# A change to a kernel

A Trainium2 kernel in Tile for eight cores. Each change is traced through the code before it is run; then its result is given, and at the end why.

## The inputs

From the reference program:

~~~python
kernel_name = 'mk_xattn_ffn_d1_seqx_r2_a79cbe'
~~~

The reference program's inputs, by name, type and shape, before any split over the cores:

~~~text
x: bfloat16 [16, 224, 512]
ctx_768: bfloat16 [16, 750, 384]
L0_xattn_Wq: bfloat16 [512, 512]
L0_xattn_bq: bfloat16 [512]
L0_xattn_Wk: bfloat16 [512, 384]
L0_xattn_bk: bfloat16 [512]
L0_xattn_Wv: bfloat16 [512, 384]
L0_xattn_bv: bfloat16 [512]
L0_xattn_Wo: bfloat16 [512, 512]
L0_xattn_bo: bfloat16 [512]
L0_ffn_w1: bfloat16 [8, 512, 256]
L0_ffn_b1: bfloat16 [8, 256]
L0_ffn_w2: bfloat16 [8, 256, 512]
L0_ffn_b2: bfloat16 [8, 512]
L0_ffn_centroids: bfloat16 [8, 512]
L0_ffn_w_route: bfloat16 [8, 512]
~~~

## The kernel

This version passes the check below.

~~~python
from concourse import mybir
from concourse.masks import make_identity
F32 = mybir.dt.float32
BF = mybir.dt.bfloat16
AF = mybir.ActivationFunctionType
ALU = mybir.AluOpType
CORES = 8
NB = 2
T = 224
TP = 112
D = 512
C = 384
KV = 750
JT = 125
NJ = 6
H = 16
E = 8
SCALE = 1.0 / (32.0 ** 0.5)
EPS = 1e-5
def input_shard_spec():
    s = ("core_a", "core_b", "hbm")
    return {"x": (s, None, None), "ctx_768": (s, None, None)}
def kernel(tc, ins, outs):
    nc = tc.nc
    ins = {k: v[tuple(slice(None) for _ in v.shape)] for k, v in ins.items()}
    out = outs[0][:, :, :]
    x, ctx = ins["x"], ins["ctx_768"]
    Wq, Wk, Wv, Wo = (ins["L0_xattn_W" + c] for c in "qkvo")
    bq, bk, bv, bo = (ins["L0_xattn_b" + c] for c in "qkvo")
    w1, b1, w2, b2 = (ins["L0_ffn_" + c] for c in ("w1", "b1", "w2", "b2"))
    cent, wroute = ins["L0_ffn_centroids"], ins["L0_ffn_w_route"]
    from contextlib import ExitStack
    with ExitStack() as es:
        cp = es.enter_context(tc.sbuf_pool(name="const", bufs=1))
        wk2 = es.enter_context(tc.sbuf_pool(name="work", bufs=2))
        pp = es.enter_context(tc.sbuf_pool(name="probs", bufs=6))
        ps_s = es.enter_context(tc.psum_pool(name="ps_s", bufs=2))
        ps_o = es.enter_context(tc.psum_pool(name="ps_o", bufs=1))
        ps_g = es.enter_context(tc.psum_pool(name="ps_g", bufs=3))
        def gen(shape, dt=F32):
            return ps_g.tile(shape, dt, name="gen", tag="gen")
        xt = [cp.tile([TP, 2, D], BF, name=f"x{b}") for b in range(NB)]
        small = cp.tile([28, 128], BF, name="small")
        rt = cp.tile([2 * E, D], BF, name="rt")
        bo_b = cp.tile([TP, D], BF, name="bo_b")
        b2p = cp.tile([128, D], BF, name="b2p")
        w1s = cp.tile([128, 4, E, 256], BF, name="w1s")
        w2s = cp.tile([128, 16, D], BF, name="w2s")
        WqT = cp.tile([128, 4, D], BF, name="WqT")
        WkT = cp.tile([128, 3, D], BF, name="WkT")
        WvT = cp.tile([128, 3, D], BF, name="WvT")
        WoT = cp.tile([128, 4, D], BF, name="WoT")
        ctxT = [cp.tile([128, 3, 752], BF, name=f"ctxT{b}") for b in range(NB)]
        for b in range(NB):
            nc.scalar.dma_start(out=xt[b][:], in_=x[b].rearrange("(t p) d -> p t d", p=TP))
        nc.gpsimd.dma_start(out=small[0:4, :], in_=bq.rearrange("(m p) -> m p", p=128))
        nc.gpsimd.dma_start(out=small[4:8, :], in_=bk.rearrange("(m p) -> m p", p=128))
        nc.gpsimd.dma_start(out=small[8:12, :], in_=bv.rearrange("(m p) -> m p", p=128))
        nc.gpsimd.dma_start(out=small[12:28, :], in_=b1.rearrange("e (h p) -> (e h) p", p=128))
        nc.gpsimd.dma_start(out=rt[0:E, :], in_=cent)
        nc.gpsimd.dma_start(out=rt[E:2 * E, :], in_=wroute)
        nc.gpsimd.dma_start(out=bo_b[:], in_=bo.rearrange("(o d) -> o d", o=1).to_broadcast([TP, D]))
        ctx_f = ctx.rearrange("b s c -> (b s) c")
        off = [0, 2]
        nc.sync.dma_start_transpose(out=WkT[:], in_=Wk)
        nc.sync.dma_start_transpose(out=ctxT[0][:], in_=ctx_f[0:752, :])
        nc.sync.dma_start_transpose(out=WqT[:], in_=Wq)
        nc.sync.dma_start_transpose(out=WvT[:], in_=Wv)
        nc.sync.dma_start_transpose(out=ctxT[1][:], in_=ctx_f[748:1500, :])
        nc.sync.dma_start_transpose(out=WoT[:], in_=Wo)
        ident = cp.tile([128, 128], BF, name="ident")
        make_identity(nc, ident[:])
        nc.gpsimd.memset(b2p[:], 0.0)
        nc.gpsimd.dma_start(out=b2p[0:E, :], in_=b2)
        for e in range(E):
            nc.gpsimd.dma_start(out=w1s[:, :, e, :], in_=w1[e].rearrange("(k p) h -> p k h", p=128))
        nc.gpsimd.dma_start(out=w2s[:], in_=w2.rearrange("e (h p) d -> p (e h) d", p=128))
        Vaug = [cp.tile([JT, NJ, H, 33], BF, name=f"V{b}") for b in range(NB)]
        for b in range(NB):
            nc.gpsimd.memset(Vaug[b][:, :, :, 32:33], 1.0)
        cols = cp.tile([128, 28], F32, name="cols")
        pt = gen([128, 28], BF)
        nc.tensor.transpose(pt[:], small[:], ident[:28, :28])
        nc.vector.tensor_copy(cols[:], pt[:])
        mhalf = cp.tile([128, 1], F32, name="mhalf")
        nc.gpsimd.memset(mhalf[:], -0.5)
        def rsqrt(ap, n):
            nc.gpsimd.tensor_tensor(ap, ap, mhalf[:n, :], ALU.pow)
        csq = cp.tile([E, D], F32, name="csq")
        cn = cp.tile([E, 1], F32, name="cn")
        nc.vector.tensor_tensor(csq[:], rt[0:E, :], rt[0:E, :], ALU.mult)
        nc.vector.reduce_sum(cn[:], csq[:], axis=mybir.AxisListType.X)
        nc.vector.tensor_scalar(cn[:], cn[:], 1e-24, None, ALU.max)
        rsqrt(cn[:], E)
        nc.vector.tensor_scalar(rt[0:E, :], rt[0:E, :], cn[:], None, ALU.mult)
        wr = cp.tile([128, 4, 16], BF, name="wr")
        pr = gen([128, 4, 16], BF)
        for k in range(4):
            nc.tensor.transpose(pr[:, k, :], rt[:, k * 128:(k + 1) * 128], ident[:16, :16])
        nc.vector.tensor_copy(wr[:], pr[:])
        def layernorm(src, dst, tag):
            st = wk2.tile([TP, 6], F32, name="st", tag="st" + tag)
            mv = wk2.tile([TP, 2], F32, name="mv", tag="mv" + tag)
            rs = wk2.tile([TP, 1], F32, name="rs", tag="rs" + tag)
            nc.vector.bn_stats(st[:], src)
            nc.vector.bn_aggr(mv[:], st[:])
            nc.vector.tensor_scalar(rs[:], mv[:, 1:2], EPS, None, ALU.add)
            rsqrt(rs[:], TP)
            nc.vector.tensor_scalar(dst, src, mv[:, 0:1], rs[:], ALU.subtract, ALU.mult)
            return mv, rs
        xb = [cp.tile([TP, 2, D], F32, name=f"xb{b}") for b in range(NB)]
        xnT = [cp.tile([128, 4, T], BF, name=f"xnT{b}") for b in range(NB)]
        QT = [cp.tile([128, 4, T], BF, name=f"QT{b}") for b in range(NB)]
        KT = [cp.tile([128, 4, KV], BF, name=f"KT{b}") for b in range(NB)]
        def transposes(src, dstT, t, n=4):
            p = gen([128, n, TP], BF)
            for k in range(n):
                nc.tensor.transpose(p[:, k, :], src[:, k * 128:(k + 1) * 128], ident[:TP, :TP])
            return p
        def ln1(b):
            for t in range(2):
                xn = wk2.tile([TP, D], BF, name="xn", tag="xn")
                layernorm(xt[b][:, t, :], xn[:], "1")
                p = transposes(xn, xnT[b], t)
                nc.vector.tensor_copy(xnT[b][:, :, t * TP:(t + 1) * TP], p[:])
                nc.gpsimd.tensor_tensor(xb[b][:, t, :], xt[b][:, t, :], bo_b[:], ALU.add)
        def qproj(b):
            for m2 in range(2):
                p = gen([128, 2, T])
                for i in range(2):
                    m = m2 * 2 + i
                    for k in range(4):
                        nc.tensor.matmul(p[:, i, :], lhsT=WqT[:, k, m * 128:(m + 1) * 128],
                                         rhs=xnT[b][:, k, :], start=(k == 0), stop=(k == 3))
                nc.vector.tensor_tensor(
                    QT[b][:, m2 * 2:m2 * 2 + 2, :], p[:],
                    cols[:, m2 * 2:m2 * 2 + 2].unsqueeze(2).to_broadcast([128, 2, T]), ALU.add)
        def kproj(b, g):
            for h in range(2):
                p = gen([128, 375])
                for k in range(3):
                    nc.tensor.matmul(p[:], lhsT=WkT[:, k, g * 128:(g + 1) * 128],
                                     rhs=ctxT[b][:, k, off[b] + h * 375:off[b] + (h + 1) * 375],
                                     start=(k == 0), stop=(k == 2))
                nc.vector.tensor_scalar(KT[b][:, g, h * 375:(h + 1) * 375], p[:],
                                        cols[:, 4 + g:5 + g], None, ALU.add)
        def vproj(b, j):
            p = gen([JT, D])
            for k in range(3):
                nc.tensor.matmul(p[:], lhsT=ctxT[b][:, k, off[b] + j * JT:off[b] + (j + 1) * JT],
                                 rhs=WvT[:, k, :], start=(k == 0), stop=(k == 2))
            nc.vector.tensor_copy(Vaug[b][:, j, :, 0:32], p[:].rearrange("p (h d) -> p h d", d=32))
        attn = [cp.tile([128, 2, D], BF, name=f"attn{b}") for b in range(NB)]
        def attention(b, g):
            o = ps_o.tile([128, 2, 4, 33], F32, name="o", tag="o")
            first = True
            for r in range(3):
                pts = []
                for half in range(2):
                    s = ps_s.tile([JT, 2, 512], F32, name="s", tag="s")
                    pts.append(s)
                for jj in range(2):
                    j = r * 2 + jj
                    for hh in range(4):
                        nc.tensor.matmul(pts[hh // 2][:, hh % 2, jj * T:(jj + 1) * T],
                                         lhsT=KT[b][32 * hh:32 * hh + 32, g, j * JT:(j + 1) * JT],
                                         rhs=QT[b][32 * hh:32 * hh + 32, g, :],
                                         start=True, stop=True)
                pbs = []
                for half in range(2):
                    pb = pp.tile([JT, 2, 2, T], BF, name="pb", tag="pb")
                    nc.scalar.activation(
                        pb[:], pts[half][:, :, 0:2 * T].rearrange("p h (j t) -> p h j t", t=T),
                        AF.Exp, scale=SCALE)
                    pbs.append(pb)
                for half in range(2):
                    for h2 in range(2):
                        hh = half * 2 + h2
                        for jj in range(2):
                            j = r * 2 + jj
                            for qt in range(2):
                                nc.tensor.matmul(o[:, qt, hh, :],
                                                 lhsT=pbs[half][:, h2, jj, qt * 96:qt * 96 + 128],
                                                 rhs=Vaug[b][:, j, g * 4 + hh, :],
                                                 start=first, stop=(j == NJ - 1), skip_group_check=True)
                                first = False
            rc = wk2.tile([128, 2, 4], F32, name="rc", tag="rc")
            nc.vector.reciprocal(rc[:], o[:, :, :, 32])
            nc.vector.tensor_tensor(
                attn[b][:, :, g * 128:(g + 1) * 128].rearrange("p q (h d) -> p q h d", d=32),
                o[:, :, :, 0:32], rc[:].unsqueeze(3).to_broadcast([128, 2, 4, 32]), ALU.mult)
        attnT = [cp.tile([128, 4, T], BF, name=f"attnT{b}") for b in range(NB)]
        x1 = [cp.tile([TP, 2, D], F32, name=f"x1{b}") for b in range(NB)]
        x1nT = [cp.tile([128, 4, T], BF, name=f"x1nT{b}") for b in range(NB)]
        gp = [cp.tile([TP, 2, 128], BF, name=f"gp{b}") for b in range(NB)]
        gB = [cp.tile([128, E, T], BF, name=f"gB{b}") for b in range(NB)]
        gT = [cp.tile([128, T], BF, name=f"gT{b}") for b in range(NB)]
        pre = [cp.tile([128, 16, T], BF, name=f"pre{b}") for b in range(NB)]
        hid = pre
        mine = cp.tile([TP, 4, D], BF, name="mine")
        every = cp.tile([TP, CORES, 4, D], BF, name="every")
        for b in range(NB):
            nc.gpsimd.memset(gp[b][:], 0.0)
        def post_attn(b):
            for g in range(4):
                p = gen([128, 2, 128], BF)
                for qt in range(2):
                    nc.tensor.transpose(p[:, qt, :], attn[b][:, qt, g * 128:(g + 1) * 128], ident[:])
                nc.vector.tensor_scalar(attnT[b][:, g, 0:128], p[:, 0, :], cols[:, 8 + g:9 + g], None, ALU.add)
                nc.vector.tensor_scalar(attnT[b][:, g, 128:T], p[:, 1, 32:128], cols[:, 8 + g:9 + g], None, ALU.add)
            for t in range(2):
                p = gen([TP, D])
                for g in range(4):
                    nc.tensor.matmul(p[:], lhsT=attnT[b][:, g, t * TP:(t + 1) * TP], rhs=WoT[:, g, :],
                                     start=(g == 0), stop=(g == 3))
                nc.vector.tensor_tensor(x1[b][:, t, :], p[:], xb[b][:, t, :], ALU.add)
                xn = wk2.tile([TP, D], BF, name="x1n", tag="x1n")
                mv, rs = layernorm(x1[b][:, t, :], xn[:], "2")
                p = transposes(xn, x1nT[b], t)
                nc.vector.tensor_copy(x1nT[b][:, :, t * TP:(t + 1) * TP], p[:])
                pl = gen([TP, 16])
                for k in range(4):
                    nc.tensor.matmul(pl[:], lhsT=x1nT[b][:, k, t * TP:(t + 1) * TP], rhs=wr[:, k, :],
                                     start=(k == 0), stop=(k == 3))
                lg = wk2.tile([TP, 16], F32, name="lg", tag="lg")
                nc.vector.tensor_copy(lg[:], pl[:])
                inv = wk2.tile([TP, 1], F32, name="inv", tag="inv")
                nc.vector.tensor_tensor(inv[:], rs[:], rs[:], ALU.mult)
                nc.vector.tensor_scalar(inv[:], inv[:], mv[:, 1:2], float(D), ALU.mult, ALU.mult)
                nc.vector.tensor_scalar(inv[:], inv[:], 1e-24, None, ALU.max)
                rsqrt(inv[:], TP)
                l8 = wk2.tile([TP, E], F32, name="l8", tag="l8")
                nc.vector.scalar_tensor_tensor(l8[:], lg[:, 0:E], inv[:], lg[:, E:16], ALU.mult, ALU.add)
                m8 = wk2.tile([TP, E], F32, name="m8", tag="m8")
                nc.vector.max(m8[:], l8[:])
                lm = wk2.tile([TP, E], F32, name="lm", tag="lm")
                nc.vector.tensor_scalar(lm[:], l8[:], m8[:, 0:1], None, ALU.subtract)
                ex = wk2.tile([TP, E], F32, name="ex", tag="ex")
                nc.scalar.activation(ex[:], lm[:], AF.Exp)
                gm = wk2.tile([TP, E], F32, name="gm", tag="gm")
                sm = wk2.tile([TP, 1], F32, name="sm", tag="sm")
                nc.vector.scalar_tensor_tensor(gm[:], l8[:], m8[:, 1:2], ex[:], ALU.is_ge, ALU.mult, accum_out=sm[:])
                nc.vector.reciprocal(sm[:], sm[:])
                nc.vector.tensor_scalar(gp[b][:, t, 0:E], gm[:], sm[:], None, ALU.mult)
                p = gen([128, TP], BF)
                nc.tensor.transpose(p[:], gp[b][:, t, :], ident[:TP, :TP])
                nc.vector.tensor_copy(gT[b][:, t * TP:(t + 1) * TP], p[:])
                for e4 in range(2):
                    p = gen([128, 4, TP])
                    for e in range(4):
                        nc.tensor.matmul(p[:, e, :], lhsT=gp[b][:, t, e4 * 4 + e:e4 * 4 + e + 1].to_broadcast([TP, 128]),
                                         rhs=ident[:TP, :TP], start=True, stop=True)
                    nc.vector.tensor_copy(gB[b][:, e4 * 4:e4 * 4 + 4, t * TP:(t + 1) * TP], p[:])
        def ffn1(b):
            for e in range(E):
                p = gen([128, 2, T])
                for h in range(2):
                    for k in range(4):
                        nc.tensor.matmul(p[:, h, :], lhsT=w1s[:, k, e, h * 128:(h + 1) * 128], rhs=x1nT[b][:, k, :],
                                         start=(k == 0), stop=(k == 3))
                nc.vector.tensor_tensor(
                    pre[b][:, 2 * e:2 * e + 2, :], p[:],
                    cols[:, 12 + 2 * e:14 + 2 * e].unsqueeze(2).to_broadcast([128, 2, T]), ALU.add)
        def gelu(b, n=2):
            for q in range(16 // n):
                nc.scalar.activation(hid[b][:, q * n:(q + 1) * n, :], pre[b][:, q * n:(q + 1) * n, :], AF.Gelu)
            for e in range(E):
                nc.vector.tensor_tensor(hid[b][:, 2 * e:2 * e + 2, :], hid[b][:, 2 * e:2 * e + 2, :],
                                        gB[b][:, e:e + 1, :].to_broadcast([128, 2, T]), ALU.mult)
        def ffn2(b):
            for t in range(2):
                p = gen([TP, D])
                nc.tensor.matmul(p[:], lhsT=gT[b][:, t * TP:(t + 1) * TP], rhs=b2p[:], start=True, stop=False)
                for k in range(16):
                    nc.tensor.matmul(p[:], lhsT=hid[b][:, k, t * TP:(t + 1) * TP], rhs=w2s[:, k, :],
                                     start=False, stop=(k == 15))
                nc.vector.tensor_tensor(mine[:, b * 2 + t, :], p[:], x1[b][:, t, :], ALU.add)
        ln1(0)
        qproj(0)
        kproj(0, 0)
        for j in range(NJ):
            vproj(0, j)
        for g in range(4):
            attention(0, g)
            if g < 3:
                kproj(0, g + 1)
        ln1(1)
        qproj(1)
        kproj(1, 0)
        for j in range(NJ):
            vproj(1, j)
        for g in range(4):
            attention(1, g)
            if g < 3:
                kproj(1, g + 1)
        post_attn(0)
        ffn1(0)
        post_attn(1)
        gelu(0)
        ffn2(0)
        ffn1(1)
        gelu(1)
        ffn2(1)
        with tc.collective(replica_groups=[list(range(8))], shared_outs=[every[:]], sems=1) as cc:
            (recv,) = cc.sems
            cc.remote_dma_broadcast_einops(every[:], mine[:], remote_sem=recv, repeat="R p q d -> S p R q d")
            cc.wait_inc(recv, 16, acquire=[every[:]])
        nc.sync.dma_start(out=out.rearrange("(r b) (t p) d -> p r (b t) d", b=2, p=TP), in_=every[:])
~~~

## The check

Each version is built for the chip and then run in the instruction-level simulator with its race detector on. The run must end, and the outputs must be finite and agree with the reference within bounds. A version can fail by a data race, a semaphore race, a deadlock, NaN or inf, wrong values, a read of memory that it has not written, or a refusal by the build. The simulator fills memory that was never written with NaN and refuses most reads of bytes that still belong to an earlier tile. Tile gives a tile its slot at its first write; tiles of one tag take their slots in the order in which the code first writes them, while other ready work may be reordered; a deadlock over slots is found when the kernel is built.

## Change 1, to the kernel above

~~~diff
--- before.py
+++ after.py
@@ -1,4 +1,6 @@
+import math
 from concourse import mybir
+from concourse.libnrt import PhysicalAddress, get_dma_mask_from_physical, logical_to_physical_core_id
 from concourse.masks import make_identity
 F32 = mybir.dt.float32
 BF = mybir.dt.bfloat16
@@ -33,7 +35,7 @@
     with ExitStack() as es:
         cp = es.enter_context(tc.sbuf_pool(name="const", bufs=1))
         wk2 = es.enter_context(tc.sbuf_pool(name="work", bufs=2))
-        pp = es.enter_context(tc.sbuf_pool(name="probs", bufs=6))
+        pp = es.enter_context(tc.sbuf_pool(name="probs", bufs=4))
         ps_s = es.enter_context(tc.psum_pool(name="ps_s", bufs=2))
         ps_o = es.enter_context(tc.psum_pool(name="ps_o", bufs=1))
         ps_g = es.enter_context(tc.psum_pool(name="ps_g", bufs=3))
@@ -51,53 +53,70 @@
         WvT = cp.tile([128, 3, D], BF, name="WvT")
         WoT = cp.tile([128, 4, D], BF, name="WoT")
         ctxT = [cp.tile([128, 3, 752], BF, name=f"ctxT{b}") for b in range(NB)]
-        for b in range(NB):
-            nc.scalar.dma_start(out=xt[b][:], in_=x[b].rearrange("(t p) d -> p t d", p=TP))
-        nc.gpsimd.dma_start(out=small[0:4, :], in_=bq.rearrange("(m p) -> m p", p=128))
-        nc.gpsimd.dma_start(out=small[4:8, :], in_=bk.rearrange("(m p) -> m p", p=128))
-        nc.gpsimd.dma_start(out=small[8:12, :], in_=bv.rearrange("(m p) -> m p", p=128))
-        nc.gpsimd.dma_start(out=small[12:28, :], in_=b1.rearrange("e (h p) -> (e h) p", p=128))
-        nc.gpsimd.dma_start(out=rt[0:E, :], in_=cent)
-        nc.gpsimd.dma_start(out=rt[E:2 * E, :], in_=wroute)
-        nc.gpsimd.dma_start(out=bo_b[:], in_=bo.rearrange("(o d) -> o d", o=1).to_broadcast([TP, D]))
         ctx_f = ctx.rearrange("b s c -> (b s) c")
         off = [0, 2]
+        nc.scalar.dma_start(out=xt[0][:], in_=x[0].rearrange("(t p) d -> p t d", p=TP))
         nc.sync.dma_start_transpose(out=WkT[:], in_=Wk)
         nc.sync.dma_start_transpose(out=ctxT[0][:], in_=ctx_f[0:752, :])
         nc.sync.dma_start_transpose(out=WqT[:], in_=Wq)
         nc.sync.dma_start_transpose(out=WvT[:], in_=Wv)
+        nc.scalar.dma_start(out=small[0:4, :], in_=bq.rearrange("(m p) -> m p", p=128))
+        nc.scalar.dma_start(out=small[4:8, :], in_=bk.rearrange("(m p) -> m p", p=128))
+        nc.scalar.dma_start(out=small[8:12, :], in_=bv.rearrange("(m p) -> m p", p=128))
+        nc.scalar.dma_start(out=small[12:28, :], in_=b1.rearrange("e (h p) -> (e h) p", p=128))
         nc.sync.dma_start_transpose(out=ctxT[1][:], in_=ctx_f[748:1500, :])
         nc.sync.dma_start_transpose(out=WoT[:], in_=Wo)
         ident = cp.tile([128, 128], BF, name="ident")
         make_identity(nc, ident[:])
-        nc.gpsimd.memset(b2p[:], 0.0)
-        nc.gpsimd.dma_start(out=b2p[0:E, :], in_=b2)
-        for e in range(E):
-            nc.gpsimd.dma_start(out=w1s[:, :, e, :], in_=w1[e].rearrange("(k p) h -> p k h", p=128))
-        nc.gpsimd.dma_start(out=w2s[:], in_=w2.rearrange("e (h p) d -> p (e h) d", p=128))
+        mhalf = cp.tile([128, 1], F32, name="mhalf")
+        nc.gpsimd.memset(mhalf[:], -0.5)
+        econst = cp.tile([128, E], F32, name="econst")
+        nc.gpsimd.memset(econst[:], math.e)
         Vaug = [cp.tile([JT, NJ, H, 33], BF, name=f"V{b}") for b in range(NB)]
         for b in range(NB):
             nc.gpsimd.memset(Vaug[b][:, :, :, 32:33], 1.0)
+        attnT = [cp.tile([128, 4, T], BF, name=f"attnT{b}") for b in range(NB)]
+        x1 = [cp.tile([TP, 2, D], F32, name=f"x1{b}") for b in range(NB)]
+        x1nT = [cp.tile([128, 4, T], BF, name=f"x1nT{b}") for b in range(NB)]
+        gp = [cp.tile([TP, 2, 128], BF, name=f"gp{b}") for b in range(NB)]
+        gB = [cp.tile([128, E, T], BF, name=f"gB{b}") for b in range(NB)]
+        gT = [cp.tile([128, T], BF, name=f"gT{b}") for b in range(NB)]
+        pre = [cp.tile([128, 16, T], BF, name=f"pre{b}") for b in range(NB)]
+        for b in range(NB):
+            nc.gpsimd.memset(gp[b][:], 0.0)
+        nc.gpsimd.memset(b2p[:], 0.0)
+        def late_loads():
+            nc.sync.dma_start(out=xt[1][:], in_=x[1].rearrange("(t p) d -> p t d", p=TP))
+            nc.sync.dma_start(out=bo_b[:], in_=bo.rearrange("(o d) -> o d", o=1).to_broadcast([TP, D]))
+            nc.sync.dma_start(out=rt[0:E, :], in_=cent)
+            nc.sync.dma_start(out=rt[E:2 * E, :], in_=wroute)
+            nc.sync.dma_start(out=b2p[0:E, :], in_=b2)
+            for e in range(E):
+                nc.sync.dma_start(out=w1s[:, :, e, :], in_=w1[e].rearrange("(k p) h -> p k h", p=128))
+            for i in range(4):
+                nc.sync.dma_start(out=w2s[:, 4 * i:4 * i + 4, :],
+                                  in_=w2[2 * i:2 * i + 2].rearrange("e (h p) d -> p (e h) d", p=128))
         cols = cp.tile([128, 28], F32, name="cols")
-        pt = gen([128, 28], BF)
-        nc.tensor.transpose(pt[:], small[:], ident[:28, :28])
-        nc.vector.tensor_copy(cols[:], pt[:])
-        mhalf = cp.tile([128, 1], F32, name="mhalf")
-        nc.gpsimd.memset(mhalf[:], -0.5)
+        wr = cp.tile([128, 4, 16], BF, name="wr")
         def rsqrt(ap, n):
             nc.gpsimd.tensor_tensor(ap, ap, mhalf[:n, :], ALU.pow)
-        csq = cp.tile([E, D], F32, name="csq")
-        cn = cp.tile([E, 1], F32, name="cn")
-        nc.vector.tensor_tensor(csq[:], rt[0:E, :], rt[0:E, :], ALU.mult)
-        nc.vector.reduce_sum(cn[:], csq[:], axis=mybir.AxisListType.X)
-        nc.vector.tensor_scalar(cn[:], cn[:], 1e-24, None, ALU.max)
-        rsqrt(cn[:], E)
-        nc.vector.tensor_scalar(rt[0:E, :], rt[0:E, :], cn[:], None, ALU.mult)
-        wr = cp.tile([128, 4, 16], BF, name="wr")
-        pr = gen([128, 4, 16], BF)
-        for k in range(4):
-            nc.tensor.transpose(pr[:, k, :], rt[:, k * 128:(k + 1) * 128], ident[:16, :16])
-        nc.vector.tensor_copy(wr[:], pr[:])
+        def bias_cols():
+            pt = gen([128, 28], BF)
+            nc.tensor.transpose(pt[:], small[:], ident[:28, :28])
+            nc.vector.tensor_copy(cols[:], pt[:])
+        def route_weights():
+            csq = cp.tile([E, D], F32, name="csq")
+            cn = cp.tile([E, 1], F32, name="cn")
+            nc.gpsimd.tensor_tensor(csq[:], rt[0:E, :], rt[0:E, :], ALU.mult)
+            nc.vector.reduce_sum(cn[:], csq[:], axis=mybir.AxisListType.X)
+            nc.vector.tensor_scalar(cn[:], cn[:], 1e-24, None, ALU.max)
+            rsqrt(cn[:], E)
+            nc.vector.tensor_scalar(rt[0:E, :], rt[0:E, :], cn[:], None, ALU.mult)
+        def route_weights_T():
+            pr = gen([128, 4, 16], BF)
+            for k in range(4):
+                nc.tensor.transpose(pr[:, k, :], rt[:, k * 128:(k + 1) * 128], ident[:16, :16])
+            nc.vector.tensor_copy(wr[:], pr[:])
         def layernorm(src, dst, tag):
             st = wk2.tile([TP, 6], F32, name="st", tag="st" + tag)
             mv = wk2.tile([TP, 2], F32, name="mv", tag="mv" + tag)
@@ -112,38 +131,37 @@
         xnT = [cp.tile([128, 4, T], BF, name=f"xnT{b}") for b in range(NB)]
         QT = [cp.tile([128, 4, T], BF, name=f"QT{b}") for b in range(NB)]
         KT = [cp.tile([128, 4, KV], BF, name=f"KT{b}") for b in range(NB)]
-        def transposes(src, dstT, t, n=4):
+        def transposes(src, n=4):
             p = gen([128, n, TP], BF)
             for k in range(n):
                 nc.tensor.transpose(p[:, k, :], src[:, k * 128:(k + 1) * 128], ident[:TP, :TP])
             return p
-        def ln1(b):
+        xn1 = [cp.tile([TP, 2, D], BF, name=f"xn1{b}") for b in range(NB)]
+        def ln1_stats(b):
             for t in range(2):
-                xn = wk2.tile([TP, D], BF, name="xn", tag="xn")
-                layernorm(xt[b][:, t, :], xn[:], "1")
-                p = transposes(xn, xnT[b], t)
-                nc.vector.tensor_copy(xnT[b][:, :, t * TP:(t + 1) * TP], p[:])
+                layernorm(xt[b][:, t, :], xn1[b][:, t, :], "1")
                 nc.gpsimd.tensor_tensor(xb[b][:, t, :], xt[b][:, t, :], bo_b[:], ALU.add)
-        def qproj(b):
-            for m2 in range(2):
-                p = gen([128, 2, T])
-                for i in range(2):
-                    m = m2 * 2 + i
-                    for k in range(4):
-                        nc.tensor.matmul(p[:, i, :], lhsT=WqT[:, k, m * 128:(m + 1) * 128],
-                                         rhs=xnT[b][:, k, :], start=(k == 0), stop=(k == 3))
-                nc.vector.tensor_tensor(
-                    QT[b][:, m2 * 2:m2 * 2 + 2, :], p[:],
-                    cols[:, m2 * 2:m2 * 2 + 2].unsqueeze(2).to_broadcast([128, 2, T]), ALU.add)
-        def kproj(b, g):
-            for h in range(2):
-                p = gen([128, 375])
-                for k in range(3):
-                    nc.tensor.matmul(p[:], lhsT=WkT[:, k, g * 128:(g + 1) * 128],
-                                     rhs=ctxT[b][:, k, off[b] + h * 375:off[b] + (h + 1) * 375],
-                                     start=(k == 0), stop=(k == 2))
-                nc.vector.tensor_scalar(KT[b][:, g, h * 375:(h + 1) * 375], p[:],
-                                        cols[:, 4 + g:5 + g], None, ALU.add)
+        def ln1_T(b, t):
+            p = transposes(xn1[b][:, t, :])
+            nc.vector.tensor_copy(xnT[b][:, :, t * TP:(t + 1) * TP], p[:])
+        def qproj(b, m2):
+            p = gen([128, 2, T])
+            for i in range(2):
+                m = m2 * 2 + i
+                for k in range(4):
+                    nc.tensor.matmul(p[:, i, :], lhsT=WqT[:, k, m * 128:(m + 1) * 128],
+                                     rhs=xnT[b][:, k, :], start=(k == 0), stop=(k == 3))
+            nc.vector.tensor_tensor(
+                QT[b][:, m2 * 2:m2 * 2 + 2, :], p[:],
+                cols[:, m2 * 2:m2 * 2 + 2].unsqueeze(2).to_broadcast([128, 2, T]), ALU.add)
+        def kproj(b, g, h):
+            p = gen([128, 375])
+            for k in range(3):
+                nc.tensor.matmul(p[:], lhsT=WkT[:, k, g * 128:(g + 1) * 128],
+                                 rhs=ctxT[b][:, k, off[b] + h * 375:off[b] + (h + 1) * 375],
+                                 start=(k == 0), stop=(k == 2))
+            nc.vector.tensor_scalar(KT[b][:, g, h * 375:(h + 1) * 375], p[:],
+                                    cols[:, 4 + g:5 + g], None, ALU.add)
         def vproj(b, j):
             p = gen([JT, D])
             for k in range(3):
@@ -151,158 +169,232 @@
                                  rhs=WvT[:, k, :], start=(k == 0), stop=(k == 2))
             nc.vector.tensor_copy(Vaug[b][:, j, :, 0:32], p[:].rearrange("p (h d) -> p h d", d=32))
         attn = [cp.tile([128, 2, D], BF, name=f"attn{b}") for b in range(NB)]
-        def attention(b, g):
-            o = ps_o.tile([128, 2, 4, 33], F32, name="o", tag="o")
-            first = True
-            for r in range(3):
-                pts = []
-                for half in range(2):
-                    s = ps_s.tile([JT, 2, 512], F32, name="s", tag="s")
-                    pts.append(s)
-                for jj in range(2):
-                    j = r * 2 + jj
-                    for hh in range(4):
-                        nc.tensor.matmul(pts[hh // 2][:, hh % 2, jj * T:(jj + 1) * T],
-                                         lhsT=KT[b][32 * hh:32 * hh + 32, g, j * JT:(j + 1) * JT],
-                                         rhs=QT[b][32 * hh:32 * hh + 32, g, :],
-                                         start=True, stop=True)
-                pbs = []
-                for half in range(2):
-                    pb = pp.tile([JT, 2, 2, T], BF, name="pb", tag="pb")
-                    nc.scalar.activation(
-                        pb[:], pts[half][:, :, 0:2 * T].rearrange("p h (j t) -> p h j t", t=T),
-                        AF.Exp, scale=SCALE)
-                    pbs.append(pb)
-                for half in range(2):
-                    for h2 in range(2):
-                        hh = half * 2 + h2
-                        for jj in range(2):
-                            j = r * 2 + jj
-                            for qt in range(2):
-                                nc.tensor.matmul(o[:, qt, hh, :],
-                                                 lhsT=pbs[half][:, h2, jj, qt * 96:qt * 96 + 128],
-                                                 rhs=Vaug[b][:, j, g * 4 + hh, :],
-                                                 start=first, stop=(j == NJ - 1), skip_group_check=True)
-                                first = False
-            rc = wk2.tile([128, 2, 4], F32, name="rc", tag="rc")
-            nc.vector.reciprocal(rc[:], o[:, :, :, 32])
+        def scores(b, g, r):
+            pts = [ps_s.tile([JT, 2, 512], F32, name="s", tag="s") for _ in range(2)]
+            for jj in range(2):
+                j = r * 2 + jj
+                for hh in range(4):
+                    nc.tensor.matmul(pts[hh // 2][:, hh % 2, jj * T:(jj + 1) * T],
+                                     lhsT=KT[b][32 * hh:32 * hh + 32, g, j * JT:(j + 1) * JT],
+                                     rhs=QT[b][32 * hh:32 * hh + 32, g, :],
+                                     start=True, stop=True)
+            pbs = []
+            for half in range(2):
+                pb = pp.tile([JT, 2, 2, T], BF, name="pb", tag="pb")
+                nc.scalar.activation(
+                    pb[:], pts[half][:, :, 0:2 * T].rearrange("p h (j t) -> p h j t", t=T),
+                    AF.Exp, scale=SCALE)
+                pbs.append(pb)
+            return pbs
+        opool = {}
+        def av(b, g, r, pbs):
+            if r == 0:
+                opool["o"] = ps_o.tile([128, 2, 4, 33], F32, name="o", tag="o")
+            o = opool["o"]
+            first = r == 0
+            for half in range(2):
+                for h2 in range(2):
+                    hh = half * 2 + h2
+                    for jj in range(2):
+                        j = r * 2 + jj
+                        for qt in range(2):
+                            nc.tensor.matmul(o[:, qt, hh, :],
+                                             lhsT=pbs[half][:, h2, jj, qt * 96:qt * 96 + 128],
+                                             rhs=Vaug[b][:, j, g * 4 + hh, :],
+                                             start=first, stop=(j == NJ - 1), skip_group_check=True)
+                            first = False
+            if r == 2:
+                rc = wk2.tile([128, 2, 4], F32, name="rc", tag="rc")
+                nc.vector.reciprocal(rc[:], o[:, :, :, 32])
+                nc.vector.tensor_tensor(
+                    attn[b][:, :, g * 128:(g + 1) * 128].rearrange("p q (h d) -> p q h d", d=32),
+                    o[:, :, :, 0:32], rc[:].unsqueeze(3).to_broadcast([128, 2, 4, 32]), ALU.mult)
+        def attn_T(b, g):
+            p = gen([128, 2, 128], BF)
+            for qt in range(2):
+                nc.tensor.transpose(p[:, qt, :], attn[b][:, qt, g * 128:(g + 1) * 128], ident[:])
+            nc.vector.tensor_scalar(attnT[b][:, g, 0:128], p[:, 0, :], cols[:, 8 + g:9 + g], None, ALU.add)
+            nc.vector.tensor_scalar(attnT[b][:, g, 128:T], p[:, 1, 32:128], cols[:, 8 + g:9 + g], None, ALU.add)
+        ln2 = {}
+        def wo(b, t):
+            p = gen([TP, D])
+            for g in range(4):
+                nc.tensor.matmul(p[:], lhsT=attnT[b][:, g, t * TP:(t + 1) * TP], rhs=WoT[:, g, :],
+                                 start=(g == 0), stop=(g == 3))
+            nc.vector.tensor_tensor(x1[b][:, t, :], p[:], xb[b][:, t, :], ALU.add)
+            xn = wk2.tile([TP, D], BF, name="x1n", tag="x1n")
+            ln2[b, t] = (xn, *layernorm(x1[b][:, t, :], xn[:], "2"))
+        def x1n_T(b, t):
+            p = transposes(ln2[b, t][0])
+            nc.vector.tensor_copy(x1nT[b][:, :, t * TP:(t + 1) * TP], p[:])
+        def logits(b, t):
+            _, mv, rs = ln2[b, t]
+            pl = gen([TP, 16])
+            for k in range(4):
+                nc.tensor.matmul(pl[:], lhsT=x1nT[b][:, k, t * TP:(t + 1) * TP], rhs=wr[:, k, :],
+                                 start=(k == 0), stop=(k == 3))
+            lg = wk2.tile([TP, 16], F32, name="lg", tag="lg")
+            nc.vector.tensor_copy(lg[:], pl[:])
+            inv = wk2.tile([TP, 1], F32, name="inv", tag="inv")
+            nc.vector.tensor_tensor(inv[:], rs[:], rs[:], ALU.mult)
+            nc.vector.tensor_scalar(inv[:], inv[:], mv[:, 1:2], float(D), ALU.mult, ALU.mult)
+            nc.vector.tensor_scalar(inv[:], inv[:], 1e-24, None, ALU.max)
+            rsqrt(inv[:], TP)
+            l8 = wk2.tile([TP, E], F32, name="l8", tag="l8")
+            nc.vector.scalar_tensor_tensor(l8[:], lg[:, 0:E], inv[:], lg[:, E:16], ALU.mult, ALU.add)
+            m8 = wk2.tile([TP, E], F32, name="m8", tag="m8")
+            nc.vector.max(m8[:], l8[:])
+            lm = wk2.tile([TP, E], F32, name="lm", tag="lm")
+            nc.vector.tensor_scalar(lm[:], l8[:], m8[:, 0:1], None, ALU.subtract)
+            ex = wk2.tile([TP, E], F32, name="ex", tag="ex")
+            nc.gpsimd.tensor_tensor(ex[:], econst[:TP, :], lm[:], ALU.pow)
+            gm = wk2.tile([TP, E], F32, name="gm", tag="gm")
+            sm = wk2.tile([TP, 1], F32, name="sm", tag="sm")
+            nc.vector.scalar_tensor_tensor(gm[:], l8[:], m8[:, 1:2], ex[:], ALU.is_ge, ALU.mult, accum_out=sm[:])
+            nc.vector.reciprocal(sm[:], sm[:])
+            nc.vector.tensor_scalar(gp[b][:, t, 0:E], gm[:], sm[:], None, ALU.mult)
+        def gates_T(b, t):
+            p = gen([128, TP], BF)
+            nc.tensor.transpose(p[:], gp[b][:, t, :], ident[:TP, :TP])
+            nc.vector.tensor_copy(gT[b][:, t * TP:(t + 1) * TP], p[:])
+        def gates_B(b, t):
+            for e4 in range(2):
+                p = gen([128, 4, TP])
+                for e in range(4):
+                    c = e4 * 4 + e
+                    nc.tensor.matmul(p[:, e, :], lhsT=gp[b][:, t, c:c + 1].to_broadcast([TP, 128]),
+                                     rhs=ident[:TP, :TP], start=True, stop=True)
+                nc.vector.tensor_copy(gB[b][:, e4 * 4:e4 * 4 + 4, t * TP:(t + 1) * TP], p[:])
+        def w1mm(b, e):
+            p = gen([128, 2, T])
+            for h in range(2):
+                for k in range(4):
+                    nc.tensor.matmul(p[:, h, :], lhsT=w1s[:, k, e, h * 128:(h + 1) * 128], rhs=x1nT[b][:, k, :],
+                                     start=(k == 0), stop=(k == 3))
+            return p
+        def gate_mul(b, e):
+            nc.vector.tensor_tensor(pre[b][:, 2 * e:2 * e + 2, :], pre[b][:, 2 * e:2 * e + 2, :],
+                                    gB[b][:, e:e + 1, :].to_broadcast([128, 2, T]), ALU.mult)
+        def ffn1_early(b, e):
+            p = w1mm(b, e)
             nc.vector.tensor_tensor(
-                attn[b][:, :, g * 128:(g + 1) * 128].rearrange("p q (h d) -> p q h d", d=32),
-                o[:, :, :, 0:32], rc[:].unsqueeze(3).to_broadcast([128, 2, 4, 32]), ALU.mult)
-        attnT = [cp.tile([128, 4, T], BF, name=f"attnT{b}") for b in range(NB)]
-        x1 = [cp.tile([TP, 2, D], F32, name=f"x1{b}") for b in range(NB)]
-        x1nT = [cp.tile([128, 4, T], BF, name=f"x1nT{b}") for b in range(NB)]
-        gp = [cp.tile([TP, 2, 128], BF, name=f"gp{b}") for b in range(NB)]
-        gB = [cp.tile([128, E, T], BF, name=f"gB{b}") for b in range(NB)]
-        gT = [cp.tile([128, T], BF, name=f"gT{b}") for b in range(NB)]
-        pre = [cp.tile([128, 16, T], BF, name=f"pre{b}") for b in range(NB)]
-        hid = pre
-        mine = cp.tile([TP, 4, D], BF, name="mine")
-        every = cp.tile([TP, CORES, 4, D], BF, name="every")
-        for b in range(NB):
-            nc.gpsimd.memset(gp[b][:], 0.0)
-        def post_attn(b):
-            for g in range(4):
-                p = gen([128, 2, 128], BF)
-                for qt in range(2):
-                    nc.tensor.transpose(p[:, qt, :], attn[b][:, qt, g * 128:(g + 1) * 128], ident[:])
-                nc.vector.tensor_scalar(attnT[b][:, g, 0:128], p[:, 0, :], cols[:, 8 + g:9 + g], None, ALU.add)
-                nc.vector.tensor_scalar(attnT[b][:, g, 128:T], p[:, 1, 32:128], cols[:, 8 + g:9 + g], None, ALU.add)
-            for t in range(2):
-                p = gen([TP, D])
-                for g in range(4):
-                    nc.tensor.matmul(p[:], lhsT=attnT[b][:, g, t * TP:(t + 1) * TP], rhs=WoT[:, g, :],
-                                     start=(g == 0), stop=(g == 3))
-                nc.vector.tensor_tensor(x1[b][:, t, :], p[:], xb[b][:, t, :], ALU.add)
-                xn = wk2.tile([TP, D], BF, name="x1n", tag="x1n")
-                mv, rs = layernorm(x1[b][:, t, :], xn[:], "2")
-                p = transposes(xn, x1nT[b], t)
-                nc.vector.tensor_copy(x1nT[b][:, :, t * TP:(t + 1) * TP], p[:])
-                pl = gen([TP, 16])
-                for k in range(4):
-                    nc.tensor.matmul(pl[:], lhsT=x1nT[b][:, k, t * TP:(t + 1) * TP], rhs=wr[:, k, :],
-                                     start=(k == 0), stop=(k == 3))
-                lg = wk2.tile([TP, 16], F32, name="lg", tag="lg")
-                nc.vector.tensor_copy(lg[:], pl[:])
-                inv = wk2.tile([TP, 1], F32, name="inv", tag="inv")
-                nc.vector.tensor_tensor(inv[:], rs[:], rs[:], ALU.mult)
-                nc.vector.tensor_scalar(inv[:], inv[:], mv[:, 1:2], float(D), ALU.mult, ALU.mult)
-                nc.vector.tensor_scalar(inv[:], inv[:], 1e-24, None, ALU.max)
-                rsqrt(inv[:], TP)
-                l8 = wk2.tile([TP, E], F32, name="l8", tag="l8")
-                nc.vector.scalar_tensor_tensor(l8[:], lg[:, 0:E], inv[:], lg[:, E:16], ALU.mult, ALU.add)
-                m8 = wk2.tile([TP, E], F32, name="m8", tag="m8")
-                nc.vector.max(m8[:], l8[:])
-                lm = wk2.tile([TP, E], F32, name="lm", tag="lm")
-                nc.vector.tensor_scalar(lm[:], l8[:], m8[:, 0:1], None, ALU.subtract)
-                ex = wk2.tile([TP, E], F32, name="ex", tag="ex")
-                nc.scalar.activation(ex[:], lm[:], AF.Exp)
-                gm = wk2.tile([TP, E], F32, name="gm", tag="gm")
-                sm = wk2.tile([TP, 1], F32, name="sm", tag="sm")
-                nc.vector.scalar_tensor_tensor(gm[:], l8[:], m8[:, 1:2], ex[:], ALU.is_ge, ALU.mult, accum_out=sm[:])
-                nc.vector.reciprocal(sm[:], sm[:])
-                nc.vector.tensor_scalar(gp[b][:, t, 0:E], gm[:], sm[:], None, ALU.mult)
-                p = gen([128, TP], BF)
-                nc.tensor.transpose(p[:], gp[b][:, t, :], ident[:TP, :TP])
-                nc.vector.tensor_copy(gT[b][:, t * TP:(t + 1) * TP], p[:])
-                for e4 in range(2):
-                    p = gen([128, 4, TP])
-                    for e in range(4):
-                        nc.tensor.matmul(p[:, e, :], lhsT=gp[b][:, t, e4 * 4 + e:e4 * 4 + e + 1].to_broadcast([TP, 128]),
-                                         rhs=ident[:TP, :TP], start=True, stop=True)
-                    nc.vector.tensor_copy(gB[b][:, e4 * 4:e4 * 4 + 4, t * TP:(t + 1) * TP], p[:])
-        def ffn1(b):
-            for e in range(E):
-                p = gen([128, 2, T])
-                for h in range(2):
-                    for k in range(4):
-                        nc.tensor.matmul(p[:, h, :], lhsT=w1s[:, k, e, h * 128:(h + 1) * 128], rhs=x1nT[b][:, k, :],
-                                         start=(k == 0), stop=(k == 3))
-                nc.vector.tensor_tensor(
-                    pre[b][:, 2 * e:2 * e + 2, :], p[:],
-                    cols[:, 12 + 2 * e:14 + 2 * e].unsqueeze(2).to_broadcast([128, 2, T]), ALU.add)
-        def gelu(b, n=2):
+                pre[b][:, 2 * e:2 * e + 2, :], p[:],
+                cols[:, 12 + 2 * e:14 + 2 * e].unsqueeze(2).to_broadcast([128, 2, T]), ALU.add)
+        def gelu_early(b, n):
             for q in range(16 // n):
-                nc.scalar.activation(hid[b][:, q * n:(q + 1) * n, :], pre[b][:, q * n:(q + 1) * n, :], AF.Gelu)
-            for e in range(E):
-                nc.vector.tensor_tensor(hid[b][:, 2 * e:2 * e + 2, :], hid[b][:, 2 * e:2 * e + 2, :],
-                                        gB[b][:, e:e + 1, :].to_broadcast([128, 2, T]), ALU.mult)
-        def ffn2(b):
-            for t in range(2):
-                p = gen([TP, D])
-                nc.tensor.matmul(p[:], lhsT=gT[b][:, t * TP:(t + 1) * TP], rhs=b2p[:], start=True, stop=False)
-                for k in range(16):
-                    nc.tensor.matmul(p[:], lhsT=hid[b][:, k, t * TP:(t + 1) * TP], rhs=w2s[:, k, :],
-                                     start=False, stop=(k == 15))
-                nc.vector.tensor_tensor(mine[:, b * 2 + t, :], p[:], x1[b][:, t, :], ALU.add)
-        ln1(0)
-        qproj(0)
-        kproj(0, 0)
-        for j in range(NJ):
-            vproj(0, j)
-        for g in range(4):
-            attention(0, g)
-            if g < 3:
-                kproj(0, g + 1)
-        ln1(1)
-        qproj(1)
-        kproj(1, 0)
-        for j in range(NJ):
-            vproj(1, j)
-        for g in range(4):
-            attention(1, g)
-            if g < 3:
-                kproj(1, g + 1)
-        post_attn(0)
-        ffn1(0)
-        post_attn(1)
-        gelu(0)
-        ffn2(0)
-        ffn1(1)
-        gelu(1)
-        ffn2(1)
-        with tc.collective(replica_groups=[list(range(8))], shared_outs=[every[:]], sems=1) as cc:
-            (recv,) = cc.sems
-            cc.remote_dma_broadcast_einops(every[:], mine[:], remote_sem=recv, repeat="R p q d -> S p R q d")
-            cc.wait_inc(recv, 16, acquire=[every[:]])
-        nc.sync.dma_start(out=out.rearrange("(r b) (t p) d -> p r (b t) d", b=2, p=TP), in_=every[:])
+                sl = slice(q * n, (q + 1) * n)
+                nc.scalar.activation(pre[b][:, sl, :], pre[b][:, sl, :], AF.Gelu)
+                for e in range(q * n // 2, (q + 1) * n // 2):
+                    gate_mul(b, e)
+        def ffn1(b, e):
+            p = w1mm(b, e)
+            for h in range(2):
+                kt = 2 * e + h
+                nc.scalar.activation(pre[b][:, kt, :], p[:, h, :], AF.Gelu, bias=cols[:, 12 + kt:13 + kt])
+            gate_mul(b, e)
+        def ffn2(b, t, dst, c0=0, c1=D):
+            p = gen([TP, c1 - c0])
+            for k in range(16):
+                nc.tensor.matmul(p[:], lhsT=pre[b][:, k, t * TP:(t + 1) * TP], rhs=w2s[:, k, c0:c1],
+                                 start=(k == 0), stop=False)
+            nc.tensor.matmul(p[:], lhsT=gT[b][:, t * TP:(t + 1) * TP], rhs=b2p[:, c0:c1], start=False, stop=True)
+            nc.vector.tensor_tensor(dst, p[:], x1[b][:, t, c0:c1], ALU.add)
+        HC = D // 2
+        y = [cp.tile([TP, 2, D], BF, name="y0"), cp.tile([TP, D], BF, name="y1"),
+             cp.tile([TP, HC], BF, name="y2"), cp.tile([TP, HC], BF, name="y3")]
+        rv = [cp.tile([TP, CORES, 2, D], BF, name="rv0"), cp.tile([TP, CORES, D], BF, name="rv1"),
+              cp.tile([TP, CORES, HC], BF, name="rv2"), cp.tile([TP, CORES, HC], BF, name="rv3")]
+        ET = mybir.EngineType
+        with tc.manual_schedule(engines={ET.PE, ET.Activation, ET.SP}):
+            late_loads()
+            bias_cols()
+            ln1_stats(0)
+            kproj(0, 0, 0)
+            kproj(0, 0, 1)
+            kproj(0, 1, 0)
+            ln1_T(0, 0)
+            ln1_T(0, 1)
+            kproj(0, 1, 1)
+            qproj(0, 0)
+            pend = scores(0, 0, 0)
+            route_weights()
+            ln1_stats(1)
+            fill = []
+            fill.append([lambda: vproj(0, 0), lambda: vproj(0, 1)])
+            fill.append([lambda: qproj(0, 1), lambda: vproj(0, 2)])
+            fill.append([lambda: vproj(0, 3), lambda: vproj(0, 4)])
+            fill.append([lambda: vproj(0, 5), lambda: kproj(0, 2, 0)])
+            fill.append([lambda: kproj(0, 2, 1), lambda: ln1_T(1, 0)])
+            fill.append([lambda: kproj(0, 3, 0), lambda: kproj(0, 3, 1)])
+            fill.append([lambda: ln1_T(1, 1), lambda: qproj(1, 0)])
+            fill.append([lambda: qproj(1, 1), lambda: kproj(1, 0, 0)])
+            fill.append([lambda: kproj(1, 0, 1), lambda: vproj(1, 0)])
+            fill.append([lambda: vproj(1, 1), lambda: vproj(1, 2)])
+            fill.append([lambda: route_weights_T(), lambda: vproj(1, 3), lambda: attn_T(0, 0)])
+            fill.append([lambda: vproj(1, 4), lambda: vproj(1, 5), lambda: attn_T(0, 1)])
+            fill.append([lambda: kproj(1, 1, 0), lambda: kproj(1, 1, 1), lambda: attn_T(0, 2)])
+            fill.append([lambda: attn_T(0, 3), lambda: wo(0, 0), lambda: wo(0, 1)])
+            fill.append([lambda: kproj(1, 2, 0), lambda: kproj(1, 2, 1)])
+            fill.append([lambda: x1n_T(0, 0), lambda: x1n_T(0, 1), lambda: kproj(1, 3, 0)])
+            fill.append([lambda: logits(0, 0), lambda: logits(0, 1), lambda: ffn1_early(0, 0)])
+            fill.append([lambda: kproj(1, 3, 1), lambda: ffn1_early(0, 1)])
+            fill.append([lambda: gates_B(0, 0), lambda: gates_T(0, 0), lambda: ffn1_early(0, 2)])
+            fill.append([lambda: gates_B(0, 1), lambda: gates_T(0, 1), lambda: ffn1_early(0, 3)])
+            fill.append([lambda: ffn1_early(0, 4)])
+            fill.append([lambda: ffn1_early(0, 5)])
+            fill.append([lambda: ffn1_early(0, 6)])
+            fill.append([lambda: ffn1_early(0, 7)])
+            rounds = [(b, g, r) for b in range(NB) for g in range(4) for r in range(3)]
+            for i, rd in enumerate(rounds):
+                for f in fill[i]:
+                    f()
+                nxt = scores(*rounds[i + 1]) if i + 1 < len(rounds) else None
+                av(*rd, pend)
+                pend = nxt
+                if i == 20:
+                    attn_T(1, 0)
+                    attn_T(1, 1)
+            gelu_early(0, 4)
+            attn_T(1, 2)
+            attn_T(1, 3)
+            wo(1, 0)
+            wo(1, 1)
+            ffn2(0, 0, y[0][:, 0, :])
+            x1n_T(1, 0)
+            x1n_T(1, 1)
+            ffn2(0, 1, y[0][:, 1, :])
+            logits(1, 0)
+            logits(1, 1)
+            ffn1(1, 0)
+            ffn1(1, 1)
+            gates_B(1, 0)
+            gates_B(1, 1)
+            gates_T(1, 0)
+            gates_T(1, 1)
+            for e in range(2, E):
+                ffn1(1, e)
+            ffn2(1, 0, y[1][:])
+            ffn2(1, 1, y[2][:], 0, HC)
+            ffn2(1, 1, y[3][:], HC, D)
+        ov = out.rearrange("(r b) (t p) d -> b t p r d", b=2, p=TP)
+        with tc.collective(replica_groups=[list(range(8))], shared_outs=[t[:] for t in rv], sems=4) as cc:
+            for arm in tc.SwitchCoreId([ET.Pool, ET.SP], n=128):
+                me = arm.logical
+                rank = me % CORES
+                base = me - rank
+                def phys(r):
+                    return logical_to_physical_core_id(base + r, arm.node_id_4)
+                dst = PhysicalAddress.from_phys(phys(0), node_id=arm.node_id_4)
+                mask = get_dma_mask_from_physical(phys(rank), phys(0))
+                for i in range(4):
+                    cc.remote_dma(rv[i][:, rank], y[i][:], remote_sem=cc.sems[i],
+                                  pid=dst.pnc, routing_id=dst.rid, dma_engine_mask=mask)
+                if rank == 0:
+                    n = sum(bin(get_dma_mask_from_physical(phys(r), phys(0))).count("1") for r in range(CORES))
+                    for i in range(4):
+                        cc.wait_inc(cc.sems[i], n, acquire=[rv[i][:]])
+                    for t in range(2):
+                        nc.sync.dma_start(out=ov[0, t], in_=rv[0][:, :, t, :])
+                    nc.sync.dma_start(out=ov[1, 0], in_=rv[1][:])
+                    nc.sync.dma_start(out=ov[1, 1][:, :, 0:HC], in_=rv[2][:])
+                    nc.sync.dma_start(out=ov[1, 1][:, :, HC:D], in_=rv[3][:])
~~~

### Trace

1. The hunks in the diff's order.
 - Imports: `math` and core-address helpers are added.
 - `probs` pool: `bufs=6` becomes 4.
 - Loads: the small bias loads move to the scalar queue. The rest go into `late_loads()` on sync, and `w2s` is loaded in four pieces.
 - Constants: `econst` [128, 8] F32 is added. The `gp` and `b2p` memsets move up.
 - Setup functions: `bias_cols`, `route_weights`, `route_weights_T`.
 - `ln1` splits into `ln1_stats` and `ln1_T`, with new tiles `xn1`. `qproj` takes `m2` and `kproj` takes `h`.
 - `attention` splits into `scores` and `av`, with `o` kept in `opool`.
 - `post_attn` splits into `attn_T`, `wo`, `x1n_T`, `logits`, `gates_T`, `gates_B`. The router exp becomes a gpsimd `pow`.
 - FFN: `ffn1_early`, `gelu_early`, `ffn1` with a fused Gelu and a gate multiply, and `ffn2` with a column range.
 - `mine`/`every` become `y`/`rv` in four pieces.
 - Driver: a manual schedule on PE, Activation and SP, `fill` lists over 24 rounds, then per-core remote DMAs to rank 0.

2. Space. `y` holds 2048+1024+512+512 = 4096 bytes, the same as `mine`. `rv` holds 8 times that, 32768, the same as `every`. `xn1` adds 4096 and tag `xn` gives back 2048. `probs` gives back 2 × 1792 = 3584. `econst` adds 32. The net is a decrease, so SBUF closes. PSUM: `s` is 4096 bytes, two banks, times 2 bufs = 4; `o` is 1056 bytes, one bank; `gen` takes 3. Total 8 of 8 banks, as before.

3. Can four `pb` slots deadlock? At trip i, `nxt = scores(*rounds[i + 1])` runs before `av(*rd, pend)`. Trip 0: `pend` holds slots 0, 1 and round 1 takes 2, 3. `av` 0 then frees 0, 1. Trip 1: round 2 takes 0, 1, whose last readers stand earlier on PE. Trip 22: round 23 waits for `av` 21, issued in trip 21. The two `s` slots are freed by the two exps of the previous round, which need only earlier PE work. No cycle is found here.

4. One `o` buffer: `av` with r == 0 takes a new `o`, and the previous one is read by the DVE at r == 2 in the trip before. Its first matmul has `start=first` true and the rest are false. The later (qt, hh) columns find their bits clear and overwrite, as the Trainium skill's PSUM page gives for disjoint columns in one bank. Closed.

5. Are `KT` and `QT` written before `scores` reads them? b=0: g=0 and g=1 are projected up front by `kproj(0, 0, *)`, `kproj(0, 1, *)`. `scores` for round 6 (g=2) is issued in trip 5; `qproj(0, 1)` is in fill 1 and `kproj(0, 2, *)` in fills 3 and 4. Round 9 is issued in trip 8 and g=3 is in fill 5. b=1: round 12 is issued in trip 11, with `kproj(1, 0, 1)` in fill 8. Round 15 is issued in trip 14, with fill 12. Round 18 in trip 17, with fill 14. Round 21 in trip 20, with `kproj(1, 3, 1)` in fill 17. All precede.

6. Are the `Vaug` blocks written before `av` reads them? Each `av(b, g, r)` reads `Vaug[b][:, j, g * 4 + hh, :]` for j = 2r and 2r+1, all 33 columns. The loop runs `for f in fill[i]: f()` first, then `scores`, then `av`.
 - Trip 0, round (0,0,0): reads j = 0, 1. Fill 0 has `vproj(0, 0)` and `vproj(0, 1)`. Written.
 - Trip 1, round (0,0,1): reads j = 2, 3. Fill 1 has `lambda: qproj(0, 1), lambda: vproj(0, 2)`. Only j = 2 is written. `vproj(0, 3)` stands in fill 2.
 - Trip 2, round (0,0,2): reads j = 4, 5. Fill 2 has `vproj(0, 3)`, `vproj(0, 4)`, while `vproj(0, 5)` is in fill 3.

7. Does anything else write those bytes? The only other writer is `nc.gpsimd.memset(Vaug[b][:, :, :, 32:33], 1.0)`, which covers column 32 alone. Columns 0:32 of j = 3 come only from the `tensor_copy` in `vproj`. Could dependency tracking bring that copy forward? Dependencies follow the traced order. At trip 1 the matmul is a read with no earlier writer of those bytes, and the later copy becomes a write after a read, so it is held behind the matmul. PE is also under `manual_schedule`, so its matmuls keep this order. The read of never-written SBUF is certain on every schedule, and again for j = 5. The pool has one slot per name, so the bytes are not merely stale values from a prior group.

8. For b=1: `vproj(1, 0)` is in fill 8, 1 and 2 in fill 9, 3 in fill 10, 4 and 5 in fill 11. Round 12 runs its `av` in trip 12, so all six precede.

9. The same test on `gB`. `ffn1` ends with `gate_mul(b, e)`, which reads `gB[b][:, e:e + 1, :]`. The tail runs `ffn1(1, 0)`, `ffn1(1, 1)`, and only then `gates_B(1, 0)`, `gates_B(1, 1)`. `gB[1]` has no memset; its only writer is the `tensor_copy` in `gates_B`. The multiplies for e = 0 and 1 therefore read a whole tile before its first write in the code, one that would not yet hold a slot. This is a second read of unwritten memory. For b=0, `gates_B(0, 0)` and `(0, 1)` are in fills 18 and 19, before `gelu_early(0, 4)`. That one closes.

10. Remaining places. `wr` is written in fill 10 and read by `logits` in fill 16. `attnT[0]` is complete with `attn_T(0, 3)` first in fill 13, before `wo`. `x1nT[0]` is written in fill 15, before `ffn1_early` in fill 16. `attn[1]` g=0 and g=1 end in rounds 14 and 17, before `attn_T` at i == 20. `ffn2` keeps `start=(k == 0)` and closes on the bias matmul. The gpsimd operands `econst`, `lm`, `csq` and `rt` are all in SBUF. `bias=cols[:, 12 + kt:13 + kt]` is a [128, 1] operand, legal for an activation.

11. Collective: four semaphores, each waited for n, the sum of mask bits over eight senders, so one semaphore serves one piece. The mask's bit count against increments rests on library lines that are not printed, so this stays open. It comes after the attention rounds in any case.

12. Weighing. Two faults of one kind are certain: `Vaug[0]` j = 3 and 5 read by `av` before `vproj` writes them, and `gB[1]` read before `gates_B(1, *)`. The first is met in run order at round 1 of attention; the second may already be met when the build places tiles. Both are reads of memory that was never written. The NaN fill would carry into outputs if the read itself were not refused, which makes NaN the runner-up. The forecast is a failure by an unwritten read.

Verdict before the run: it reads memory that it has not written, or goes out of bounds (chance of passing: 3 in 100).

### Result

The version read memory that it had not written, or went out of bounds.

~~~text
concourse.bass_interp.WorkerFailure: Worker process crashed during simulation: 1 (exit code 1), 2 (exit code 1), 3 (exit code 1), 4 (exit code 1), 5 (exit code 1), 6 (exit code 1), 7 (exit code 1), 8 (exit code 1)
Worker 1 raised RuntimeError: Attempt to read data for sbuf tensor V0_146 (id: 23) accessed memory that's partially uninitialized
(The other workers' errors are in this exception's `raised`, and on stderr.)
~~~

## Trying a fix

Step 6 found this fault: the message's `V0_146` is `Vaug[0]`, read at j = 3 and j = 5 before `vproj` writes those blocks. Each must stand in its own round's fill. Step 9's unwritten `gB[1]` is the same slip, so `gates_B(1, *)` must precede `ffn1(1, 0)`.

~~~diff
--- before.py
+++ after.py
@@ -322,7 +322,7 @@
             fill = []
             fill.append([lambda: vproj(0, 0), lambda: vproj(0, 1)])
-            fill.append([lambda: qproj(0, 1), lambda: vproj(0, 2)])
-            fill.append([lambda: vproj(0, 3), lambda: vproj(0, 4)])
-            fill.append([lambda: vproj(0, 5), lambda: kproj(0, 2, 0)])
+            fill.append([lambda: qproj(0, 1), lambda: vproj(0, 2), lambda: vproj(0, 3)])
+            fill.append([lambda: vproj(0, 4), lambda: vproj(0, 5)])
+            fill.append([lambda: kproj(0, 2, 0)])
             fill.append([lambda: kproj(0, 2, 1), lambda: ln1_T(1, 0)])
             fill.append([lambda: kproj(0, 3, 0), lambda: kproj(0, 3, 1)])
@@ -366,8 +366,8 @@
             logits(1, 0)
             logits(1, 1)
+            gates_B(1, 0)
+            gates_B(1, 1)
             ffn1(1, 0)
             ffn1(1, 1)
-            gates_B(1, 0)
-            gates_B(1, 1)
             gates_T(1, 0)
             gates_T(1, 1)
~~~

Fills 1 and 2 now write j = 2 to 5 before the rounds that read them, and `gB[1]` is complete before its first multiply. No tile is added, so space is unchanged, and `gates_B` needs only `gp` and `ident`, so PE order gains no cycle. What remains is the collective that the first fault hid: the sum of mask bits must equal the increments of eight senders. That rests on unprinted lines, yet looks consistent, so a pass is likely. Chance of passing: 84 in 100.

The patched version passed the check.

The run confirms that the two moves together pass the check; the patched version was not run on a chip. No run tested the `gates_B` hunk alone. The patch cures the unwritten reads. It gives up `ffn1(1, 0)` and `ffn1(1, 1)` as PE work between `logits` and `gates_B`; calling `gate_mul` for them after the gates would keep it. "Each must stand in its own round's fill" is too strict: an earlier fill also serves.

## Why change 1 failed

The rule is that a block is written, in the traced order, before the first instruction that reads it: a later copy cannot feed an earlier matmul. It comes from the message and the code's order. Before the change all six `vproj(0, j)` ran before `attention(0, g)`, and `post_attn(1)` filled `gB[1]` before `gelu(1)` multiplied by it. A chip would be harmed too: nothing in the code puts V into those bytes before the product is accumulated into `o`.

The trace in hindsight. The forecast was right, by the real cause. Steps 6 and 7 decided it, and both hold. Step 1 is wrong in two details: the load of `xt[0]` stays on the scalar queue and the transposing loads stay outside `late_loads()`, and the `b2p` memset moves down, behind those of `Vaug` and `gp`; neither bears on the failure. Step 10 is wrong in one detail: `ffn2` does not keep `start=(k == 0)`, since before the change the bias matmul opened the group with `start=True` and the loop over k had `start=False`; the new order is sound too. Step 9 named a second fault, in `gB[1]`, which the message does not show; the patched version removes it. Step 12 thought that the build might already meet it, but the build let that read through and the simulation stopped at `Vaug[0]`. Step 11 left open the mask's bit count against the increments. The failure does not reach it; the patched version leaves the collective alone and passed.

To carry over. When projections are spread as filler between pipelined attention rounds, list for each round the blocks it reads and check that their writers stand before that read in the traced order. Here what `av` reads may be written in the round's own filler slot or an earlier one, but what `scores` reads must be written at least one slot earlier, since `scores` is issued a trip ahead. Check a multiply fused into a helper in the same way: its gate must be written before the helper is called.
